# Layer stack: selective scan, tanh mixing, attention variants and gated experts

A Trainium2 kernel in raw Bass, and a series of changes to it. Each change is traced through the code, then its result is given.

The kernel keeps `hid` and `res` in SBUF and runs eight phases over them, one batch row after another, with a `barrier()` between parts. Each engine has one semaphore that every `op` raises by 1; `step` also waits for its own count, and `Engine.wait` emits nothing for a point that is `None` or already covered by `seen`. PSUM banks pass from PE to V and A through `Ring`, whose `take` waits on the point given to `release`; in the chunk loop of `phase_M`, banks 4 to 7 pass through `yfree` instead. In `phase_M`, `chunk_front(i + 1)` is issued ahead of `chunk_back(i)`: the front fills two-slot buffers by the parity of the chunk, and the back goes through the single buffers `zz`, `yy` and `state`. TensorE completes matmuls, transposes included, in program order, as the Trainium skill states in "TensorE: Matmul & The Clock Gate".

## The inputs

The reference program's inputs, by name, type and shape:

~~~text
L0_attn_a_hidden_states: float32 [2, 2048, 128]
L0_attn_a_router_w: float32 [128, 4]
L0_attn_a_router_b: float32 [4]
L0_attn_a_ln_g: float32 [4, 128]
L0_attn_a_ln_b: float32 [4, 128]
L0_attn_a_m_win: float32 [128, 512]
L0_attn_a_m_conv: float32 [4, 256]
L0_attn_a_m_alog: float32 [256]
L0_attn_a_m_wbc: float32 [256, 128]
L0_attn_a_m_wdt: float32 [256]
L0_attn_a_m_dtb: float32 [256]
L0_attn_a_m_dskip: float32 [256]
L0_attn_a_m_wout: float32 [256, 128]
L0_attn_a_tc_theta: float32 []
L0_attn_a_tc_w: float32 [128, 128]
L0_attn_a_tc_b: float32 [128]
L0_attn_a_w_q: float32 [128, 128]
L0_attn_a_w_k: float32 [128, 128]
L0_attn_a_w_v: float32 [128, 128]
L0_attn_a_w_o: float32 [128, 128]
L0_attn_a_wlam_conv: float32 [4, 128]
L0_attn_a_moe_wg: float32 [128, 8]
L0_attn_a_moe_w1: float32 [8, 128, 512]
L0_attn_a_moe_b1: float32 [8, 512]
L0_attn_a_moe_w2: float32 [8, 512, 128]
L0_attn_a_moe_b2: float32 [8, 128]
L0_attn_b_W_q: float32 [128, 128]
L0_attn_b_b_q: float32 [128]
L0_attn_b_W_k: float32 [128, 128]
L0_attn_b_b_k: float32 [128]
L0_attn_b_W_v: float32 [128, 128]
L0_attn_b_b_v: float32 [128]
L0_attn_b_W_o: float32 [128, 128]
L0_attn_b_b_o: float32 [128]
L0_ffn_Wq: float32 [128, 1024]
L0_ffn_bq: float32 [1024]
L0_ffn_Wk: float32 [128, 1024]
L0_ffn_bk: float32 [1024]
L0_ffn_Wv: float32 [128, 1024]
L0_ffn_bv: float32 [1024]
L0_ffn_Wr: float32 [128, 16]
L0_ffn_br: float32 [16]
L0_ffn_Wo: float32 [256, 128]
L0_ffn_bo: float32 [128]
~~~

## The kernel

This version passes the check below. Parts that the changes do not touch are left out, as marked.

~~~python
from contextlib import ExitStack
import numpy as np
import concourse.bass as bass
from concourse import mybir
from concourse.alu_op_type import AluOpType as ALU
F32, BF16, I32 = mybir.dt.float32, mybir.dt.bfloat16, mybir.dt.int32
ACT = mybir.ActivationFunctionType
X = mybir.AxisListType.X
P = 128
D = 128
BANK = 512
NEG_LOG = 7
class Engine:
    def __init__(self, queue, sem):
        self.q, self.sem, self.count, self.seen = queue, sem, 0, {}
    def op(self, ins):
        ins.then_inc(self.sem, 1)
        self.count += 1
        return (self.sem, self.count)
    def step(self, ins):
        point = self.op(ins)
        self.wait(point)
        return point
    def now(self):
        return (self.sem, self.count)
    def wait(self, *points):
        for p in points:
            if p is None or p[1] <= 0 or self.seen.get(p[0].name, 0) >= p[1]:
                continue
            self.q.wait_ge(p[0], p[1])
            self.seen[p[0].name] = p[1]
class Loads:
    def __init__(self, engine, sem):
        self.e, self.sem, self.count = engine, sem, 0
    def start(self, dst, src):
        self.e.q.dma_start(dst, src).then_inc(self.sem, 16)
        self.count += 16
        return (self.sem, self.count)
    def now(self):
        return (self.sem, self.count)
class Ring:
    def __init__(self, pe, groups):
        self.pe, self.groups, self.free, self.at = pe, groups, [None] * len(groups), 0
    def take(self):
        k = self.at
        self.at = (k + 1) % len(self.groups)
        self.pe.wait(self.free[k])
        return k, self.groups[k]
    def release(self, k, point):
        self.free[k] = point
def wide(ap, dim, n):
    shape = list(ap.shape)
    shape[dim] = n
    return ap.broadcast_to(shape)
def level_masks():
    s, t = np.arange(P)[:, None], np.arange(P)[None, :]
    sums, pairs = np.zeros((P, 9, P), np.float32), np.zeros((P, NEG_LOG, P), np.float32)
    for l in range(NEG_LOG):
        h = 1 << l
        same = (s // (2 * h)) == (t // (2 * h))
        s2, t2 = (s % (2 * h)) >= h, (t % (2 * h)) >= h
        sums[:, l] = same & ((~t2 & ~s2 & (s > t)) | (t2 & s2 & (s <= t)))
        pairs[:, l] = same & ~s2 & t2
    sums[:, 7] = s > t
    sums[:, 8] = s <= t
    return sums, pairs
def constants():
    sums, pairs = level_masks()
    h, o = np.arange(16)[:, None], np.arange(16)[None, :]
    before = (o < h).astype(np.float32).reshape(1, 256)
    return {
        "c_ident": np.eye(P, dtype=np.float32),
        "c_sums": sums,
        "c_pairs": pairs,
        "c_before": np.repeat(before, P, 0),
        "c_index": np.repeat(np.arange(16, dtype=np.float32)[None], P, 0),
        "c_before8": np.repeat((np.arange(8)[None] < np.arange(8)[:, None]).astype(np.float32).reshape(1, 64), P, 0),
    }
def build(nc, a, out, shape, phases=("H", "M", "T", "C", "D", "E", "F", "E2")):
    NB, S, _ = shape
    NT = S // P
    R = NB * NT
    ctx = ExitStack()
    with ctx:
        sem = lambda n: ctx.enter_context(nc.semaphore(n))
        PE, V, A, G = (Engine(q, sem(n)) for q, n in
                       ((nc.tensor, "pe_done"), (nc.vector, "dve_done"), (nc.scalar, "act_done"),
                        (nc.gpsimd, "pool_done")))
        SP = Engine(nc.sync, sem("sp_done"))
        engines = (PE, V, A, G, SP)
        loads = []
        def new_loads(name, engine=None):
            l = Loads(engine or SP, sem(name))
            loads.append(l)
            return l
        def barrier():
            points = [e.now() for e in engines] + [l.now() for l in loads]
            for e in engines:
                e.wait(*points)
        def sb(stack, name, shp, dt=F32):
            return stack.enter_context(nc.sbuf_tensor(name, shp, dt))
        psum = ctx.enter_context(nc.psum_tensor("psum", [P, 8, BANK], F32))
        bank = lambda k: psum[:, k, :]
        def bcast(ap, n):
            return wide(ap.rearrange("(o n) -> o n", o=1), 0, n)
# ... lines 106 to 108 left out
        PAD = 4
# ... lines 110 to 131 left out
        V.step(nc.vector.tensor_copy(identb[:, :], ident[:, :]))
        def layernorm(src, dst, b, eps, j=None):
            t0 = b * NT
            for i in range(NT):
# ... lines 136 to 152 left out
            return V.now()
        def to_channels(ring, src, ready, n=NT, dst=None, off=PAD):
            dst = chan if dst is None else dst
            PE.wait(ready)
# ... lines 157 to 203 left out
        def phase_M():
            DI = a["m_conv"].shape[1]
            N = a["m_wbc"].shape[1] // 2
            C2 = DI // P
            CK = a["m_conv"].shape[0]
            with ExitStack() as st:
# ... lines 210 to 255 left out
                for b in range(NB):
# ... lines 257 to 302 left out
                    def chunk_front(i):
                        s = i % 2
                        k, (bk,) = misc.take()
                        for c in range(C2):
                            last = nc.tensor.transpose(bank(bk)[:, c * P:(c + 1) * P], xz[:, i, c * P:(c + 1) * P], ident[:, :])
                        A.wait(PE.op(last), pt.get(("pe_back", i - 2)), pt.get(("bc_read", i - 2)))
                        xr = A.op(nc.scalar.copy(xT[:, s], bank(bk)[:, 0:C2 * P].rearrange("p (c t) -> p c t", c=C2)))
                        misc.release(k, xr)
# ... lines 311 to 319 left out
                        A.op(nc.scalar.copy(bctok[:, s, :], bank(bk)[:, 0:2 * N]))
                        bcr = A.op(nc.scalar.copy(bct[:, s], bank(bk)[0:N, P:3 * P].rearrange("p (c t) -> p c t", c=2)))
                        misc.release(k, bcr)
                        PE.wait(bcr)
                        for j in range(5):
                            kd, (bd,) = dring.take()
                            for h in range(2):
                                if 2 * j + h < 9:
                                    last = nc.tensor.matmul(bank(bd)[:, h * DI:(h + 1) * DI], sums[:, 2 * j + h, :], dta[:, i, :],
                                                            start=True, stop=True)
                                else:
                                    last = nc.tensor.matmul(bank(bd)[0:N, h * DI:(h + 1) * DI], ones[:, 0:N], dta[:, i, :],
                                                            start=True, stop=True)
                            A.wait(PE.op(last), pt.get(("z_read", i - 2)), pt.get(("state", i - 2)))
                            if j < 4:
                                p = A.op(nc.scalar.activation(dec[:, s, 2 * j:2 * j + 2, :],
                                                              bank(bd).rearrange("p (l n) -> p l n", l=2), ACT.Exp))
                            else:
                                A.op(nc.scalar.activation(dec[:, s, 8, :], bank(bd)[:, 0:DI], ACT.Exp))
                                p = A.op(nc.scalar.activation(total[:, s, :], bank(bd)[0:N, DI:2 * DI], ACT.Exp))
                            dring.release(kd, p)
                            if j == 3:
                                early = p
                        k, (bk,) = misc.take()
                        gp = PE.op(nc.tensor.matmul(bank(bk)[:, 0:P], bct[:, s, 0, :], bct[:, s, 1, :], start=True, stop=True))
                        V.wait(gp, pt.get(("pe_back", i - 2)))
                        p = V.op(nc.vector.tensor_tensor(gm[:, s], wide(bank(bk)[:, 0:P].rearrange("p (o n) -> p o n", o=1), 1, NEG_LOG),
                                                         pairs[:, :, :], ALU.mult))
                        misc.release(k, p)
                        V.wait(bcr, pt.get(("bc_read", i - 1)))
                        V.op(nc.vector.tensor_tensor_reduce(gjunk[:, :], bctok[:, s, 0:N], bctok[:, s, N:2 * N], 1.0, 0.0,
                                                            ALU.mult, ALU.add, gtt[:, s, :]))
                        pt["bc_read", i] = V.now()
                        V.wait(early)
                        pt["val", i] = V.op(nc.vector.tensor_tensor(val[:, s], dec[:, s, 0:8, :],
                                                                    wide(dtx[:, i:i + 1, :], 1, 8), ALU.mult))
                        G.wait(pt.get(("y_read", i - 2)))
                        G.op(nc.gpsimd.tensor_tensor(skip[:, s, :], xz[:, i, 0:DI], dskip[:, :], ALU.mult))
                        pt["skip", i] = G.now()
                        pt["decays", i] = A.now()
                    def chunk_back(i):
                        s = i % 2
                        PE.wait(pt["val", i], yfree[0], pt.get(("state", i - 1)))
                        for l in range(NEG_LOG):
                            nc.tensor.matmul(bank(4 + l // 2)[:, (l % 2) * DI:(l % 2 + 1) * DI], gm[:, s, l, :], val[:, s, l, :],
                                             start=True, stop=True)
                        yp = PE.op(nc.tensor.matmul(bank(7)[:, DI:2 * DI], bct[:, s, 1, :], state[:, :], start=True, stop=True))
                        k, (bk,) = misc.take()
                        hp = PE.op(nc.tensor.matmul(bank(bk)[0:N, 0:DI], bctok[:, s, 0:N], val[:, s, 7, :], start=True, stop=True))
                        pt["pe_back", i] = hp
                        V.wait(yp, pt["decays", i], pt.get(("y_read", i - 1)))
                        V.op(nc.vector.tensor_tensor(zz[:, 0:7, :], psum[:, 4:8, :].rearrange("p b (l n) -> p (b l) n", l=2)[:, 0:7, :],
                                                     dec[:, s, 0:7, :], ALU.mult))
                        V.op(nc.vector.tensor_tensor(zz[:, 7, :], bank(7)[:, DI:2 * DI], dec[:, s, 8, :], ALU.mult))
                        yfree[0] = pt["z_read", i] = V.now()
                        V.step(nc.vector.tensor_tensor(state[:, :], state[:, :], total[:, s, :], ALU.mult))
                        V.wait(hp)
                        p = V.op(nc.vector.tensor_tensor(state[:, :], state[:, :], bank(bk)[0:N, 0:DI], ALU.add))
                        pt["state", i] = p
                        misc.release(k, p)
                        V.wait(pt["z_read", i], pt.get(("y_turned", i - 1)))
                        V.op(nc.vector.tensor_reduce(yy[:, :], zz[:, :, :].rearrange("p l n -> p n l"), X, ALU.add))
                        V.wait(pt["skip", i])
                        V.step(nc.vector.scalar_tensor_tensor(skip[:, s, :], dtx[:, i, :], gtt[:, s, :], skip[:, s, :], ALU.mult, ALU.add))
                        V.step(nc.vector.tensor_tensor(yy[:, :], yy[:, :], skip[:, s, :], ALU.add))
                        p = V.step(nc.vector.tensor_tensor(yy[:, :], yy[:, :], xz[:, i, DI:2 * DI], ALU.mult))
                        pt["y_read", i] = p
                        PE.wait(p)
                        k, (bk,) = misc.take()
                        for c in range(C2):
                            last = nc.tensor.transpose(bank(bk)[:, c * P:(c + 1) * P], yy[:, c * P:(c + 1) * P], ident[:, :])
                        tp = PE.op(last)
                        pt["y_turned", i] = tp
                        A.wait(tp)
                        yr = A.op(nc.scalar.copy(yT[:, :, :], bank(bk)[:, 0:C2 * P].rearrange("p (c t) -> p c t", c=C2)))
                        misc.release(k, yr)
                        PE.wait(yr)
                        k, (bk,) = misc.take()
                        for c in range(C2):
                            last = nc.tensor.matmul(bank(bk)[:, 0:D], yT[:, c, :], wout[:, c, :], start=(c == 0), stop=(c == C2 - 1))
                        op = PE.op(last)
                        V.wait(op)
                        A.wait(op)
                        h = hid[:, b * NT + i, :]
                        p = V.op(nc.vector.scalar_tensor_tensor(h, bank(bk)[:, 0:D], mask[:, b, 0:1], h, ALU.mult, ALU.add))
                        misc.release(k, p)
                    chunk_front(0)
                    for i in range(NT):
                        if i + 1 < NT:
                            chunk_front(i + 1)
                        chunk_back(i)
                    barrier()
        def phase_T():
            with ExitStack() as st:
# ... lines 414 to 419 left out
                mixed = sb(st, "tc_mixed", [P, NT, D])
                ld = new_loads("tc_loads")
                ld.start(w[:, :], a["tc_w"])
                ld.start(bias[:, :], a["tc_b"].rearrange("(o n) -> o n", o=1))
                ld.start(th[:, :], wide(a["tc_theta"].rearrange("(o n) -> o n", o=1), 0, P))
                V.wait(ld.now()); PE.wait(ld.now())
                BIG = float(1.5 * 2 ** 23)
# ... lines 427 to 439 left out
                for b in range(NB):
                    ring = Ring(PE, [(k,) for k in range(8)])
                    done = to_channels(ring, norm, layernorm(hid, norm[:, :, :], b, 1e-6, 1))
                    PE.wait(*done)
                    for g in range(NT // 4):
                        k, (bk,) = ring.take()
                        for q in range(4):
                            o = bank(bk)[:, q * D:(q + 1) * D]
                            nc.tensor.matmul(o, chan[:, PAD + (4 * g + q) * P:PAD + (4 * g + q + 1) * P], w[:, :], start=True, stop=False)
                            last = nc.tensor.matmul(o, ones[0:1, :], bias[:, :], start=False, stop=True)
                        A.wait(PE.op(last))
                        p = A.op(nc.scalar.activation(tanh[:, 4 * g:4 * g + 4, :], bank(bk).rearrange("p (q n) -> p q n", q=4), ACT.Tanh))
                        ring.release(k, p)
                    V.step(nc.vector.tensor_scalar(mixed[:, :, :], norm[:, :, :], cs[:, 0:1], None, ALU.mult))
                    V.wait(A.now())
                    V.step(nc.vector.scalar_tensor_tensor(mixed[:, :, :], tanh[:, :, :], cs[:, 1:2], mixed[:, :, :], ALU.mult, ALU.add))
                    h = hid[:, b * NT:(b + 1) * NT, :]
                    V.step(nc.vector.scalar_tensor_tensor(h, mixed[:, :, :], mask[:, b, 1:2], h, ALU.mult, ALU.add))
                    barrier()
        NG, HD, NH, ROWS = 9, 8, 16, 96
        def phase_C():
            B2 = S // 2
            CT = B2 // P
            HB = NH // 4
            with ExitStack() as st:
                wqkv = sb(st, "w_qkv", [P, 3 * D])
                wo = sb(st, "w_o", [P, D])
                cw = sb(st, "wlam_conv", [P, 4])
                ld = new_loads("wlam_loads")
                for j, n in enumerate(("w_q", "w_k", "w_v")):
                    ld.start(wqkv[:, j * D:(j + 1) * D], a[n])
                ld.start(wo[:, :], a["w_o"])
                with nc.allow_non_contiguous_dma("4 taps a channel"):
                    ld.start(cw[:, :], a["wlam_conv"].rearrange("k d -> d k"))
                chs = sb(st, "wl_scaled", [P, S])
                aT = sb(st, "wl_sum", [P, B2])
                dT = sb(st, "wl_diff", [P, B2])
                qf = sb(st, "wl_q", [P, 2, 2 * D])
                pr = [sb(st, f"wl_part{n}", [P, 2, 2 * D], F32 if n == 0 else BF16) for n in range(3)]
                uq = sb(st, "wl_q_rows", [P, CT, NH, ROWS], BF16)
                uk = sb(st, "wl_k_rows", [P, CT, NH, ROWS], BF16)
                qT = sb(st, "wl_qT", [ROWS, 4, B2], BF16)
# ... lines 482 to 489 left out
                oT = sb(st, "wl_oT2", [P, B2])
                yp = sb(st, "wl_y", [P, S + 4])
                cv = sb(st, "wl_cv", [P, S])
                for e in (PE, V, A, G):
                    e.wait(ld.now())
                V.op(nc.vector.memset(vp[:, :, :, :], 0.0))
                V.op(nc.vector.memset(yp[:, :], 0.0))
                G.op(nc.gpsimd.memset(uq[:, :, :, NG * HD:ROWS], 0.0))
                G.op(nc.gpsimd.memset(uk[:, :, :, NG * HD:ROWS], 0.0))
                V.wait(V.now()); G.wait(G.now())
                V.op(nc.vector.memset(vp[:, :, :, HD:HD + 1], 1.0))
                G.op(nc.gpsimd.memset(uk[:, :, :, NG * HD:NG * HD + 3], 1.0))
                for b in range(NB):
                    ring = Ring(PE, [(k,) for k in range(8)])
                    done = to_channels(ring, norm, layernorm(hid, norm[:, :, :], b, 1e-6, 2))
                    V.wait(*done)
                    INV = 0.7071067811865476
                    V.step(nc.vector.tensor_scalar(chs[:, :], chan[:, PAD:PAD + S], INV, None, ALU.mult))
                    eo = chs[:, :].rearrange("p (t e) -> p t e", e=2)
                    V.op(nc.vector.tensor_tensor(aT[:, :], eo[:, :, 0], eo[:, :, 1], ALU.add))
                    PE.wait(V.now())
                    V.op(nc.vector.tensor_tensor(dT[:, :], eo[:, :, 0], eo[:, :, 1], ALU.subtract))
                    used = [None, None]
                    for i in range(CT):
                        s = i % 2
                        k, (bk,) = ring.take()
                        A.wait(PE.op(nc.tensor.matmul(bank(bk)[:, 0:3 * D], aT[:, i * P:(i + 1) * P], wqkv[:, :], start=True, stop=True)), used[s])
                        A.op(nc.scalar.copy(qf[:, s, :], bank(bk)[:, 0:2 * D]))
                        p = A.op(nc.scalar.copy(vp[:, i, :, 0:HD], bank(bk)[:, 2 * D:3 * D].rearrange("p (h x) -> p h x", x=HD)))
                        ring.release(k, p)
                        split3(qf[:, s, :], pr[0][:, s, :], pr[1][:, s, :], pr[2][:, s, :], p,
                               [(uq[:, i], 0, True), (uk[:, i], D, False)])
                        used[s] = used_all()
                    if b:
                        G.op(nc.gpsimd.memset(uq[:, :, :, NG * HD:NG * HD + 3], 0.0))
                    barrier()
                    tr = Ring(PE, [(0,), (1,)])
                    sr = Ring(PE, [(2, 3), (4, 5), (6, 7)])
                    rows_done = [None, None]
                    for h in range(NH):
                        s = h % 4
                        PE.wait(G.now(), V.now() if h == 0 else None)
                        head_rows(tr, uq, qT, h, s, CT, rows_done)
                        pts = head_rows(tr, uk, kT, h, s, CT, rows_done)
                        PE.wait(*pts)
                        for i in range(CT):
                            k, bks = sr.take()
                            for j in range(B2 // BANK):
                                last = nc.tensor.matmul(bank(bks[j]), qT[:, s, i * P:(i + 1) * P], kT[:, s, j * BANK:(j + 1) * BANK],
                                                        start=True, stop=True)
# ... lines 540 to 542 left out
                            sr.release(k, p)
                    barrier()
                    mr = NG * HD
                    V.step(nc.vector.tensor_copy(uq[:, :, :, mr], negm[:, :, :]))
                    V.step(nc.vector.tensor_tensor(mrest[:, :, :], negm[:, :, :], uq[:, :, :, mr], ALU.subtract))
                    V.step(nc.vector.tensor_copy(uq[:, :, :, mr + 1], mrest[:, :, :]))
                    V.step(nc.vector.tensor_tensor(mrest[:, :, :], mrest[:, :, :], uq[:, :, :, mr + 1], ALU.subtract))
                    V.step(nc.vector.tensor_copy(uq[:, :, :, mr + 2], mrest[:, :, :]))
                    PE.wait(V.now())
                    tr = Ring(PE, [(0,), (1,)])
                    sr = Ring(PE, [(2, 3), (4, 5)])
                    orr = Ring(PE, [(6, 7)])
                    SC = 1.0 / float(np.sqrt(HD))
# ... lines 556 to 564 left out
                        def av(item):
                            kt, hh, slot, ep = item
                            PE.wait(ep)
                            for j in range(2):
                                last = nc.tensor.matmul(bank((o0, o1)[j])[32 * hh:32 * hh + 32, :], vp[:, kt, 4 * hg + hh, :],
                                                        pe_[:, slot, j * BANK:(j + 1) * BANK], start=(kt == 0), stop=(kt == CT - 1),
                                                        skip_group_check=True, tile_position=(0, 32 * hh))
                            return PE.op(last)
# ... lines 573 to 636 left out
                    barrier()
        def split3(src, rest, hi, mid, ready, targets):
            def spread(g, part, point):
                for e, (dst, c0, q_side) in enumerate(targets):
                    rows = dst[:, :, 0:NG * HD].rearrange("p h (i j x) -> p h i j x", i=3, j=3)
                    src8 = part[:, c0:c0 + D].rearrange("p (h x) -> p h x", x=HD)
                    for c in range(3):
                        o = rows[:, :, g, c, :] if q_side else rows[:, :, c, g, :]
                        if c == 0:
                            A.wait(point)
                            A.op(nc.scalar.copy(o, src8))
                        elif c == 1 or e == 0:
                            G.wait(point)
                            G.op(nc.gpsimd.tensor_copy(o, src8))
                        else:
                            V.wait(point)
                            V.op(nc.vector.tensor_copy(o, src8))
            V.wait(ready)
            p = V.step(nc.vector.tensor_copy(hi, src))
            spread(0, hi, p)
            V.step(nc.vector.tensor_tensor(rest, src, hi, ALU.subtract))
            p = V.step(nc.vector.tensor_copy(mid, rest))
            spread(1, mid, p)
            V.wait(G.now(), A.now())
            p = V.step(nc.vector.tensor_tensor(hi, rest, mid, ALU.subtract))
            spread(2, hi, p)
        def used_all():
            V.wait(G.now())
            V.wait(A.now())
            A.wait(V.now())
            return None
        def head_rows(ring, u, dst, h, s, n, done):
            pts = []
            for g in range(n // 8 if n >= 8 else 1):
# ... lines 671 to 680 left out
        def phase_D():
            E_, _, FF = a["moe_w1"].shape
            FT = FF // P
            with ExitStack() as st:
# ... lines 685 to 708 left out
                for b in range(NB):
# ... lines 710 to 725 left out
                    V.step(nc.vector.tensor_tensor(cmp_[:, :, :], cmp_[:, :, :], eq[:, :, :], ALU.add))
                    V.op(nc.vector.tensor_reduce(gt[:, :, :], sq(cmp_), X, ALU.add))
                    V.step(nc.vector.tensor_reduce(mx[:, :], lg[:, :, :], X, ALU.max))
                    V.step(nc.vector.tensor_scalar(gt[:, :, :], gt[:, :, :], 2.0, None, ALU.is_lt))
                    col = lambda t: wide(t[:, :].rearrange("p (i o) -> p i o", o=1), 2, E_)
                    V.step(nc.vector.tensor_tensor(lg[:, :, :], lg[:, :, :], col(mx), ALU.subtract))
                    A.wait(V.now())
                    p = A.op(nc.scalar.activation(lg[:, :, :], lg[:, :, :], ACT.Exp))
                    V.wait(p)
                    V.step(nc.vector.tensor_tensor(gt[:, :, :], gt[:, :, :], lg[:, :, :], ALU.mult))
                    V.step(nc.vector.tensor_reduce(mx[:, :], gt[:, :, :], X, ALU.add))
                    V.step(nc.vector.reciprocal(mx[:, :], mx[:, :]))
                    V.step(nc.vector.tensor_tensor(gt[:, :, :], gt[:, :, :], col(mx), ALU.mult))
                    V.step(nc.vector.tensor_scalar(gt[:, :, :], gt[:, :, :], mask[:, b, 3:4], None, ALU.mult))
                    barrier()
                    r1 = Ring(PE, [(0,), (1,), (2,), (3,)])
                    r2 = Ring(PE, [(4,), (5,), (6,), (7,)])
                    hread = [None, None]
                    pend = []
                    added = {}
                    def down(item):
                        g, e, s, ready = item
                        PE.wait(ready)
                        k, (bk,) = r2.take()
                        for q in range(4):
                            o = bank(bk)[:, q * D:(q + 1) * D]
                            for f in range(FT):
                                nc.tensor.matmul(o, hbuf[:, s, f, q * P:(q + 1) * P], w2[:, e * FT + f, :], start=(f == 0), stop=False)
                            last = nc.tensor.matmul(o, ones[0:1, :], b2[:, e, :], start=False, stop=True)
                        p = PE.op(last)
                        V.wait(p)
                        for q in range(4):
                            t = 4 * g + q
                            h = hid[:, b * NT + t, :]
                            V.wait(added.get(t))
                            v = added[t] = V.op(nc.vector.scalar_tensor_tensor(h, bank(bk)[:, q * D:(q + 1) * D], gt[:, t, e:e + 1], h, ALU.mult, ALU.add))
                        r2.release(k, v)
                        return p
                    n = 0
                    for g in range(NT // 4):
                        for e in range(E_):
                            s = n % 2
                            n += 1
                            for f in range(FT):
                                k, (bk,) = r1.take()
                                p = PE.op(nc.tensor.matmul(bank(bk), w1[:, e, f * P:(f + 1) * P],
                                                           chan[:, PAD + g * BANK:PAD + (g + 1) * BANK], start=True, stop=True))
                                A.wait(p, hread[s])
                                p = A.op(nc.scalar.activation(hbuf[:, s, f, :], bank(bk), ACT.Gelu_apprx_tanh,
                                                              bias=b1[:, e * FT + f:e * FT + f + 1]))
                                r1.release(k, p)
                            pend.append((g, e, s, p))
                            if len(pend) > 1:
                                it = pend.pop(0)
                                hread[it[2]] = down(it)
                    while pend:
                        down(pend.pop(0))
                    barrier()
                    x = res[:, b * NT:(b + 1) * NT, :]
                    V.step(nc.vector.tensor_tensor(x, x, hid[:, b * NT:(b + 1) * NT, :], ALU.add))
                    barrier()
        def phase_E(tag):
            NHE, HDE, NA = 16, 64, 4
            with ExitStack() as st:
# ... lines 790 to 831 left out
                for b in range(NB):
# ... lines 833 to 864 left out
                    V.step(nc.vector.tensor_copy(idi[:, :], idf[:, :]))
                    SP.wait(V.now())
                    SP.wait(PE.now())
                    for j in range(NA):
                        hsel = nc.sync.value_load(idi[0:1, j:j + 1], min_val=0, max_val=NHE - 1)
# ... lines 870 to 892 left out
                    SC = 1.0 / float(np.sqrt(HDE))
                    for j in range(NA):
                        ring = Ring(PE, [(k,) for k in range(8)])
                        for g in range(S // BANK):
                            for n in range(2):
# ... lines 898 to 907 left out
                                mid = V.step(nc.vector.tensor_copy(parts[:, 1, :], q32[:, n, :]))
                                A.wait(mid); G.wait(mid)
                                if n == 0:
                                    A.op(nc.scalar.copy(qhh[:, cs], parts[:, 0, :]))
# ... lines 912 to 926 left out
                        def front(i):
# ... lines 928 to 930 left out
                            for hf in range(2):
                                k, bks = sr.take()
                                for jj in range(2):
# ... lines 934 to 937 left out
                                    last = nc.tensor.matmul(bank(bks[jj]), qhl[:, qs], klh[:, cs], start=False, stop=True)
                                V.wait(PE.op(last), pt.get(("exp", i - 2)))
                                V.op(nc.vector.tensor_reduce(m2[:, s, hf:hf + 1], psum[:, bks[0]:bks[0] + 2, :].rearrange("p b n -> p (b n)"), X, ALU.max))
                                ks.append((k, bks))
                            V.wait(V.now())
                            V.step(nc.vector.tensor_reduce(nm[:, s:s + 1], m2[:, s, :], X, ALU.max))
                            V.step(nc.vector.tensor_scalar(nm[:, s:s + 1], nm[:, s:s + 1], -SC, None, ALU.mult))
                            A.wait(V.now(), pt.get(("turned", i - 2)))
                            for hf in range(2):
                                k, bks = ks[hf]
# ... lines 948 to 952 left out
                        def back(i):
                            s = i % 2
                            PE.wait(pt["exp", i])
                            for g in range(NT // 4):
# ... lines 957 to 960 left out
                                e = A if g % 2 else V
                                e.wait(p, pt.get(("av", i - 2)))
                                o = pT[:, s, 4 * g:4 * g + 4, :].rearrange("p q n -> p (q n)")
                                c = A.op(nc.scalar.copy(o, bank(bk))) if g % 2 else V.op(nc.vector.tensor_copy(o, bank(bk)))
# ... lines 965 to 971 left out
                            pt["av", i] = p
                            V.wait(p, pt.get(("proj", i - 2)))
                            c = V.op(nc.vector.tensor_copy(oT[:, s, :], bank(bk)[0:HDE, 0:P]))
                            orr.release(k, c)
# ... lines 976 to 990 left out
        def phase_F():
            HID = a["W_q"].shape[1]
            with ExitStack() as st:
# ... lines 994 to 1024 left out
                SCALE = float(1.0 / np.sqrt(np.float32(HID)))
                rows_done = [None, None]
                for b in range(NB):
# ... lines 1028 to 1034 left out
                    def prep(i):
                        s = i % 2
                        k, (bk,) = tr.take()
                        p = PE.op(nc.tensor.matmul(bank(bk)[:, 0:3 * HID], chan[:, PAD + i * P:PAD + (i + 1) * P], w[:, :], start=True, stop=True))
                        V.wait(p, pt.get(("split", i - 2)), pt.get(("turned", i - 2)))
                        V.op(nc.vector.tensor_tensor(qf[:, s, :], bank(bk)[:, 0:2 * HID], bias[:, 0:2, :].rearrange("p n h -> p (n h)"), ALU.add))
                        p = V.op(nc.vector.tensor_tensor(vf[:, s, :], bank(bk)[:, 2 * HID:3 * HID], bias[:, 2, :], ALU.add))
# ... lines 1042 to 1045 left out
                        V.step(nc.vector.tensor_reduce(dg[:, s, :], dj[:, :].rearrange("p (h x) -> p h x", x=HD), X, ALU.add))
                        G.wait(pt.get(("turned", i - 2))); A.wait(pt.get(("turned", i - 2)))
                        split3(qf[:, s, :], pr[0][:, s, :], pr[1][:, s, :], pr[2][:, s, :], p, [(uq[:, s], 0, True), (uk[:, s], HID, False)])
                        split = (G.now(), V.now(), A.now())
                        used_all()
                        PE.wait(*split)
                        for u, dst in ((uq, qT), (uk, kT)):
                            for g in range(2):
# ... lines 1054 to 1057 left out
                                p = PE.op(last)
                                A.wait(p, pt.get(("scored", i - 2)))
                                c = A.op(nc.scalar.copy(dst[:, s, g * 8 * P:(g + 1) * 8 * P], bvw))
                                tr.release(k, c)
                        pt["turned", i] = p
                        pt["rows", i] = c
                    def score(i, jb, hf):
# ... lines 1065 to 1072 left out
                        p = V.op(nc.vector.tensor_reduce(mh[:, s, jb, hf:hf + 1], blk, X, ALU.max, negate=True))
                        A.wait(p, junked[-3] if len(junked) > 2 else None)
                        p = A.op(nc.scalar.activation(junk[:, len(junked) % 3, :], blk, ACT.Exp, bias=mh[:, s, jb, hf:hf + 1],
                                                      accum_out=sh[:, s, jb, hf:hf + 1]))
                        junked.append(p)
                        sr.release(k, p)
                    def close(i):
# ... lines 1080 to 1092 left out
                        V.step(nc.vector.tensor_tensor(mm[:, :], mm[:, :], dg[:, s, :], ALU.mult))
                        p = V.step(nc.vector.tensor_tensor(ov[:, :].rearrange("p (h x) -> p h x", x=HD), vf[:, s, :].rearrange("p (h x) -> p h x", x=HD),
                                                       wide(mm[:, :].rearrange("p (h o) -> p h o", o=1), 2, HD), ALU.mult))
                        PE.wait(p)
                        k, (bk,) = tr.take()
# ... lines 1098 to 1109 left out
                    prep(0)
                    for i in range(NT):
                        PE.wait(pt["rows", i])
                        for jb in range(NH):
                            for hf in range(2):
                                score(i, jb, hf)
                            if jb == 4 and i >= 1:
                                close(i - 1)
                            if jb == 10 and i + 1 < NT:
                                prep(i + 1)
                    close(NT - 1)
                    barrier()
        run = {"H": phase_H, "M": phase_M, "T": phase_T, "C": phase_C, "D": phase_D,
               "E": lambda: phase_E("_1"), "F": phase_F, "E2": lambda: phase_E("_2")}
        for ph in phases:
            run[ph]()
        store = new_loads("store")
        barrier()
        store.start(out.rearrange("b (i p) d -> p (b i) d", p=P), res[:, :, :])
        SP.wait(store.now())
def kernel(**inputs):
    import concourse.bacc as bacc
    from concourse.bass_utils import run_bass_kernel_spmd
    nc = bacc.Bacc("TRN2", target_bir_lowering=False, num_devices=1)
    arrays, aps = {}, {}
    for name, value in {**inputs, **constants()}.items():
        short = name.replace("L0_attn_a_", "").replace("L0_attn_b_", "").replace("L0_ffn_", "")
        v = np.ascontiguousarray(value)
        if v.ndim == 0:
            v = v.reshape(1)
        arrays["in_" + short] = v
        aps[short] = nc.dram_tensor("in_" + short, v.shape, mybir.dt.from_np(v.dtype), kind="ExternalInput").ap()
    shape = inputs["L0_attn_a_hidden_states"].shape
    out = nc.dram_tensor("out", shape, F32, kind="ExternalOutput").ap()
    build(nc, aps, out, shape)
    r = run_bass_kernel_spmd(nc, [arrays], core_ids=[0])
    return r.results[0]["out"]
~~~

## The check

Each version is built for the chip and then run in the instruction-level simulator with its race detector on. The run must end, and the outputs must be finite and agree with the reference within bounds. A version can fail by a data race (a PSUM bank conflict among them), a semaphore race, a deadlock, NaN or inf, wrong values, a read of memory that it has not written, or a refusal by the build. The simulator fills memory that was never written with NaN and refuses most reads of bytes that still belong to an earlier tile.

## Change 1, to the kernel above

~~~diff
--- before.py
+++ after.py
@@ -389,7 +389,7 @@
                         for c in range(C2):
                             last = nc.tensor.transpose(bank(bk)[:, c * P:(c + 1) * P], yy[:, c * P:(c + 1) * P], ident[:, :])
                         tp = PE.op(last)
-                        pt["y_turned", i] = tp
+                        V.wait(tp)
                         A.wait(tp)
                         yr = A.op(nc.scalar.copy(yT[:, :, :], bank(bk)[:, 0:C2 * P].rearrange("p (c t) -> p c t", c=C2)))
                         misc.release(k, yr)
@@ -457,6 +457,15 @@
                     V.step(nc.vector.scalar_tensor_tensor(h, mixed[:, :, :], mask[:, b, 1:2], h, ALU.mult, ALU.add))
                     barrier()
         NG, HD, NH, ROWS = 9, 8, 16, 96
+        def split_rows(src, dst, t, q_side, parts):
+            r1, hi, mid = parts
+            s3 = src.rearrange("p (h x) -> p h x", x=HD)
+            def spread(g, part):
+                rows = dst[:, :, 0:NG * HD].rearrange("p h (i j x) -> p h i j x", i=3, j=3)
+                for c in range(3):
+                    o = rows[:, :, g, c, :] if q_side else rows[:, :, c, g, :]
+                    G.op(nc.gpsimd.tensor_copy(o, part.rearrange("p (h x) -> p h x", x=HD)))
+            return spread
         def phase_C():
             B2 = S // 2
             CT = B2 // P
~~~

The change replaces the recording of pt["y_turned", i] with an immediate V.wait(tp), and adds a function split_rows. Two things are to be checked: whether the transposes that read yy in one chunk are complete before the next chunk's tensor_reduce rewrites yy, and whether PE can reach tp without needing any V op that is queued behind V.wait(tp).

PE reads `yy` in the `C2` transposes, and `tp = PE.op(last)` puts the increment on the last of them. TensorE completes them in program order, so `pe_done` at `tp` means that all have read `yy`. `V.wait(tp)` now stands in V's queue ahead of V's next op, the `scalar_tensor_tensor` into `h`, and the next chunk's `tensor_reduce` into `yy` is behind that op. The old lookup `pt.get(("y_turned", i - 1))` returns `None`, which `Engine.wait` passes over. The rewrite of `yy` stays behind the transposes.

On its way to `tp`, PE meets `PE.wait(p)`, with `p` the product step on `yy` that V has already done, and `misc.take()`, whose point was stored by an earlier `release`. Each such point was returned by an op emitted before `V.wait(tp)`. V points among them precede that wait in V's own queue, and A points rest on waits for points emitted earlier still. No circle closes. `split_rows` is only defined; the diff adds no call of this new name.

Verdict: it passes the check.

Result: the version passed the check.

## Change 2, to the kernel above

~~~diff
--- before.py
+++ after.py
@@ -377,7 +377,6 @@
                         p = V.op(nc.vector.tensor_tensor(state[:, :], state[:, :], bank(bk)[0:N, 0:DI], ALU.add))
                         pt["state", i] = p
                         misc.release(k, p)
-                        V.wait(pt["z_read", i], pt.get(("y_turned", i - 1)))
                         V.op(nc.vector.tensor_reduce(yy[:, :], zz[:, :, :].rearrange("p l n -> p n l"), X, ALU.add))
                         V.wait(pt["skip", i])
                         V.step(nc.vector.scalar_tensor_tensor(skip[:, s, :], dtx[:, i, :], gtt[:, s, :], skip[:, s, :], ALU.mult, ALU.add))
~~~

The change removes the V.wait on pt["z_read", i] and on the previous chunk's y_turned that stood before the tensor_reduce into yy. Two things are to be checked: whether both writes of zz are complete before the tensor_reduce reads it, and whether the previous chunk's transposes have finished reading yy before the tensor_reduce rewrites it.

V writes `zz` with two `V.op` calls; call their counts n+1 and n+2, so `pt["z_read", i]` is n+2. The next V instruction is the `V.step` that multiplies `state` by `total`, count n+3, and `step` makes V wait until `dve_done` reaches n+3. The Trainium skill's "VectorE: DVE Perf Modes" says that the drain after each op does not make a same-engine read after a write safe and that a semaphore does; this step supplies one. The removed wait for n+2 was below `seen` and emitted nothing. Both writes are complete when the `tensor_reduce` starts.

In the previous chunk the transposes of `yy` end at `tp`, count m on `pe_done`. The output matmuls follow, and `op = PE.op(last)` is m+1. `V.wait(op)` precedes the `scalar_tensor_tensor` into `h`, so V passes m+1, and with it m, before it reaches any op of the next `chunk_back`. For `i` = 0 the lookup gave `None`, and the `barrier()` that ends a batch orders the one before. `yy` is free when it is rewritten.

Verdict: it passes the check.

Result: the version passed the check.

## Change 3, on top of change 1

~~~diff
--- before.py
+++ after.py
@@ -346,7 +346,7 @@
                         p = V.op(nc.vector.tensor_tensor(gm[:, s], wide(bank(bk)[:, 0:P].rearrange("p (o n) -> p o n", o=1), 1, NEG_LOG),
                                                          pairs[:, :, :], ALU.mult))
                         misc.release(k, p)
-                        V.wait(bcr, pt.get(("bc_read", i - 1)))
+                        V.wait(bcr)
                         V.op(nc.vector.tensor_tensor_reduce(gjunk[:, :], bctok[:, s, 0:N], bctok[:, s, N:2 * N], 1.0, 0.0,
                                                             ALU.mult, ALU.add, gtt[:, s, :]))
                         pt["bc_read", i] = V.now()
@@ -367,7 +367,7 @@
                         k, (bk,) = misc.take()
                         hp = PE.op(nc.tensor.matmul(bank(bk)[0:N, 0:DI], bctok[:, s, 0:N], val[:, s, 7, :], start=True, stop=True))
                         pt["pe_back", i] = hp
-                        V.wait(yp, pt["decays", i], pt.get(("y_read", i - 1)))
+                        V.wait(yp, pt["decays", i])
                         V.op(nc.vector.tensor_tensor(zz[:, 0:7, :], psum[:, 4:8, :].rearrange("p b (l n) -> p (b l) n", l=2)[:, 0:7, :],
                                                      dec[:, s, 0:7, :], ALU.mult))
                         V.op(nc.vector.tensor_tensor(zz[:, 7, :], bank(7)[:, DI:2 * DI], dec[:, s, 8, :], ALU.mult))
@@ -377,7 +377,6 @@
                         p = V.op(nc.vector.tensor_tensor(state[:, :], state[:, :], bank(bk)[0:N, 0:DI], ALU.add))
                         pt["state", i] = p
                         misc.release(k, p)
-                        V.wait(pt["z_read", i], pt.get(("y_turned", i - 1)))
                         V.op(nc.vector.tensor_reduce(yy[:, :], zz[:, :, :].rearrange("p l n -> p n l"), X, ALU.add))
                         V.wait(pt["skip", i])
                         V.step(nc.vector.scalar_tensor_tensor(skip[:, s, :], dtx[:, i, :], gtt[:, s, :], skip[:, s, :], ALU.mult, ALU.add))
@@ -1131,7 +1130,19 @@
         run = {"H": phase_H, "M": phase_M, "T": phase_T, "C": phase_C, "D": phase_D,
                "E": lambda: phase_E("_1"), "F": phase_F, "E2": lambda: phase_E("_2")}
         for ph in phases:
-            run[ph]()
+            if ph == "LOADH":
+                l = new_loads("devh")
+                l.start(hid[:, :, :], a["dev_h"].rearrange("b (i p) d -> p (b i) d", p=P))
+                V.wait(V.now()); V.step(nc.vector.memset(mask[:, :, :], 1.0))
+                barrier()
+            elif ph == "STOREH":
+                l = new_loads("devo")
+                barrier()
+                l.start(out.rearrange("b (i p) d -> p (b i) d", p=P), hid[:, :, :])
+                SP.wait(l.now())
+                return
+            else:
+                run[ph]()
         store = new_loads("store")
         barrier()
         store.start(out.rearrange("b (i p) d -> p (b i) d", p=P), res[:, :, :])
~~~

The change drops the bc_read, y_read, z_read and y_turned points from waits of V in phase_M, and adds LOADH and STOREH branches to the phase loop. Two things are to be checked: whether successive tensor_tensor_reduce writes of the single buffer gjunk stay ordered by some remaining wait, and whether accesses to zz and yy stay ordered within and across chunks.

`gjunk` has one buffer, and `chunk_front(0)` and `chunk_front(1)` are issued back to back before any `chunk_back`. V's ops for chunk 0 end with `gm` at count n, the `tensor_tensor_reduce` at n+1 and `val` at n+2. Chunk 1 then brings `V.wait(gp, ...)`, where `pe_back` gives `None`, and `V.wait(bcr)`. `gp` is PE's: the `misc.release(k, p)` it may stand behind carries `gm`, count n. `bcr` is A's, and A's waits on `bc_read` and `state` two chunks back are `None`. The second write of `gjunk` is thus ordered after n, while the first is n+1. The two writes race. The sums go to `gtt[:, s, :]`, slot 0 and then slot 1, so the sums do not overwrite each other; the detector's ordering rule is broken.

`zz` is ordered by the `V.step` on `state` after its writes and the `V.step` on `skip` after its read. `yy` is guarded by `V.wait(tp)`. These hold, and the version falls on `gjunk`.

Verdict: it fails with a data race.

Result: the version failed with a data race.

~~~text
RaceCondition: Single-core race (core 0)
WRITE(m_gjunk) without proper synchronization with prior op WRITE(m_gjunk) which is DVE instruction #233, but this WRITE is only synchronized with DVE instructions through #232.
Prior Instruction I-741 : DVE TENSOR_TENSOR_REDUCE wait:S[act_done]>=43 out=[dt.float32@m_gjunk_set:[[64, 128], [1, 64]], dt.float32@m_gdiag_set:[[2, 128], [1, 1]]] in=[dt.float32@m_bc_set:[[256, 128], [1, 64]], dt.float32@m_bc_set+64:[[256, 128], [1, 64]], 0, 1] isa_opcode=174 verify=True op_name=TENSOR_TENSOR_REDUCE rd1_en=True subdim=0 shape=CustomDveShape.TTSS imm2=0.0 row=1 perf_max=0 stateful=False 
[cut]
~~~

## Change 4, to the kernel above

This one passes the check and is taken as given; some later changes start from it.

~~~diff
--- before.py
+++ after.py
@@ -1122,7 +1122,19 @@
         run = {"H": phase_H, "M": phase_M, "T": phase_T, "C": phase_C, "D": phase_D,
                "E": lambda: phase_E("_1"), "F": phase_F, "E2": lambda: phase_E("_2")}
         for ph in phases:
-            run[ph]()
+            if ph == "LOADH":
+                l = new_loads("devh")
+                l.start(hid[:, :, :], a["dev_h"].rearrange("b (i p) d -> p (b i) d", p=P))
+                V.wait(V.now()); V.step(nc.vector.memset(mask[:, :, :], 1.0))
+                barrier()
+            elif ph == "STOREH":
+                l = new_loads("devo")
+                barrier()
+                l.start(out.rearrange("b (i p) d -> p (b i) d", p=P), hid[:, :, :])
+                SP.wait(l.now())
+                return
+            else:
+                run[ph]()
         store = new_loads("store")
         barrier()
         store.start(out.rearrange("b (i p) d -> p (b i) d", p=P), res[:, :, :])
~~~

## Change 5, to the kernel above

~~~diff
--- before.py
+++ after.py
@@ -367,7 +367,7 @@
                         k, (bk,) = misc.take()
                         hp = PE.op(nc.tensor.matmul(bank(bk)[0:N, 0:DI], bctok[:, s, 0:N], val[:, s, 7, :], start=True, stop=True))
                         pt["pe_back", i] = hp
-                        V.wait(yp, pt["decays", i], pt.get(("y_read", i - 1)))
+                        V.wait(yp, pt["decays", i])
                         V.op(nc.vector.tensor_tensor(zz[:, 0:7, :], psum[:, 4:8, :].rearrange("p b (l n) -> p (b l) n", l=2)[:, 0:7, :],
                                                      dec[:, s, 0:7, :], ALU.mult))
                         V.op(nc.vector.tensor_tensor(zz[:, 7, :], bank(7)[:, DI:2 * DI], dec[:, s, 8, :], ALU.mult))
~~~

The change removes the previous chunk's y_read point from the V.wait that precedes the writes of zz in chunk_back. Two things are to be checked: whether the previous chunk's tensor_reduce has finished reading zz before V rewrites it, and whether the remaining points, yp and pt["decays", i], cover the PSUM banks and the dec slot that these writes read.

In the previous chunk V reads `zz` in the `tensor_reduce` into `yy`; call its count r. The next V op is the `V.step` on `skip[:, s, :]`, count r+1, and V blocks there until `dve_done` is r+1, which takes the increment of r. Two more steps on `yy` follow, and `y_read` is r+3, a count V has already waited for. The removed point was therefore within `seen` and emitted no instruction. The old contents of `zz` have been read before the new writes begin.

The writes read PSUM banks 4 to 7. Seven matmuls fill `bank(4 + l // 2)` in halves of 256 columns, up to the first half of bank 7, and `yp` is the eighth, into `bank(7)[:, DI:2 * DI]`. PE completes them in program order, so `yp` covers all eight halves. `pt["decays", i]` is `A.now()` at the end of `chunk_front(i)`, behind the activations that fill `dec[:, s]`, levels 0 to 8. Both inputs of both writes are complete.

Verdict: it passes the check.

Result: the version passed the check.

## Change 6, on top of change 4

~~~diff
--- before.py
+++ after.py
@@ -367,7 +367,7 @@
                         k, (bk,) = misc.take()
                         hp = PE.op(nc.tensor.matmul(bank(bk)[0:N, 0:DI], bctok[:, s, 0:N], val[:, s, 7, :], start=True, stop=True))
                         pt["pe_back", i] = hp
-                        V.wait(yp, pt["decays", i], pt.get(("y_read", i - 1)))
+                        V.wait(yp, pt["decays", i])
                         V.op(nc.vector.tensor_tensor(zz[:, 0:7, :], psum[:, 4:8, :].rearrange("p b (l n) -> p (b l) n", l=2)[:, 0:7, :],
                                                      dec[:, s, 0:7, :], ALU.mult))
                         V.op(nc.vector.tensor_tensor(zz[:, 7, :], bank(7)[:, DI:2 * DI], dec[:, s, 8, :], ALU.mult))
@@ -377,7 +377,6 @@
                         p = V.op(nc.vector.tensor_tensor(state[:, :], state[:, :], bank(bk)[0:N, 0:DI], ALU.add))
                         pt["state", i] = p
                         misc.release(k, p)
-                        V.wait(pt["z_read", i], pt.get(("y_turned", i - 1)))
                         V.op(nc.vector.tensor_reduce(yy[:, :], zz[:, :, :].rearrange("p l n -> p n l"), X, ALU.add))
                         V.wait(pt["skip", i])
                         V.step(nc.vector.scalar_tensor_tensor(skip[:, s, :], dtx[:, i, :], gtt[:, s, :], skip[:, s, :], ALU.mult, ALU.add))
~~~

The change removes from chunk_back the y_read point before the writes of zz and the whole V.wait on z_read and y_turned before the tensor_reduce. Two things are to be checked: whether the writes of zz and the tensor_reduce that reads it stay ordered in both directions across chunks, and whether the previous chunk's transposes have finished reading yy before it is rewritten.

V's order in one `chunk_back` is: `zz[:, 0:7, :]` at n+1, `zz[:, 7, :]` at n+2, the `V.step` on `state` at n+3, the addition to `state` at n+4, the `tensor_reduce` at n+5, then the `V.step` on `skip` at n+6. The step at n+3 holds V until `dve_done` shows n+3, so both writes are complete before the reduce reads. The step at n+6 holds V until the reduce at n+5 has finished, and the next chunk's writes of `zz` come later in the queue. Both directions are ordered by steps that remain; the removed `z_read` and `y_read` points were already in `seen`.

The transposes read `yy` and end at `tp`. The output matmuls wait for `yr`, the copy that A makes behind `A.wait(tp)`, and end at `op`, the next count on `pe_done`. `V.wait(op)` stands before the update of `h`, so every V op of the following `chunk_back` comes after the transposes. `yy` is not rewritten under them.

Verdict: it passes the check.

Result: the version passed the check.

## Change 7, on top of change 4

This one passes the check and is taken as given; a later change starts from it.

~~~diff
--- before.py
+++ after.py
@@ -457,6 +457,15 @@
                     V.step(nc.vector.scalar_tensor_tensor(h, mixed[:, :, :], mask[:, b, 1:2], h, ALU.mult, ALU.add))
                     barrier()
         NG, HD, NH, ROWS = 9, 8, 16, 96
+        def split_rows(src, dst, t, q_side, parts):
+            r1, hi, mid = parts
+            s3 = src.rearrange("p (h x) -> p h x", x=HD)
+            def spread(g, part):
+                rows = dst[:, :, 0:NG * HD].rearrange("p h (i j x) -> p h i j x", i=3, j=3)
+                for c in range(3):
+                    o = rows[:, :, g, c, :] if q_side else rows[:, :, c, g, :]
+                    G.op(nc.gpsimd.tensor_copy(o, part.rearrange("p (h x) -> p h x", x=HD)))
+            return spread
         def phase_C():
             B2 = S // 2
             CT = B2 // P
~~~

## Change 8, on top of change 1

~~~diff
--- before.py
+++ after.py
@@ -389,7 +389,7 @@
                         for c in range(C2):
                             last = nc.tensor.transpose(bank(bk)[:, c * P:(c + 1) * P], yy[:, c * P:(c + 1) * P], ident[:, :])
                         tp = PE.op(last)
-                        V.wait(tp)
+                        pt["y_turned", i] = tp
                         A.wait(tp)
                         yr = A.op(nc.scalar.copy(yT[:, :, :], bank(bk)[:, 0:C2 * P].rearrange("p (c t) -> p c t", c=C2)))
                         misc.release(k, yr)
~~~

The change replaces the immediate V.wait(tp) in chunk_back with a recording of tp in pt["y_turned", i]. Two things are to be checked: whether the next chunk's V.wait looks up that point before its tensor_reduce rewrites yy, and whether no V op between the transposes and that wait writes yy or otherwise needs tp.

The point is stored as `pt["y_turned", i]`, and the next `chunk_back`, for i+1, asks for `pt.get(("y_turned", i - 1))` with its own index, which is the same key. That `V.wait` stands directly before the `tensor_reduce` into `yy`. Within the same chunk `V.wait(op)` comes earlier still: with `tp` at count m on `pe_done`, `op` is m+1. V has passed m+1 by then, so the lookup finds `seen` already high enough. The rewrite of `yy` is ordered behind the transposes.

Right after the transposes V's first op is the `scalar_tensor_tensor` into `h`. It reads `bank(bk)`, which the output matmuls fill, and `V.wait(op)` is ahead of it. The printed V ops that follow write `gm`, `gjunk`, `gtt`, `val`, `zz` and `state`, and all of them stand behind `op`, hence behind `tp`. The reader of the transposes' own bank is A, which keeps `A.wait(tp)` before its copy to `yT`. V loses nothing by passing `tp` later.

Verdict: it passes the check.

Result: the version passed the check.

## Change 9, on top of change 7

~~~diff
--- before.py
+++ after.py
@@ -367,7 +367,7 @@
                         k, (bk,) = misc.take()
                         hp = PE.op(nc.tensor.matmul(bank(bk)[0:N, 0:DI], bctok[:, s, 0:N], val[:, s, 7, :], start=True, stop=True))
                         pt["pe_back", i] = hp
-                        V.wait(yp, pt["decays", i], pt.get(("y_read", i - 1)))
+                        V.wait(yp, pt["decays", i])
                         V.op(nc.vector.tensor_tensor(zz[:, 0:7, :], psum[:, 4:8, :].rearrange("p b (l n) -> p (b l) n", l=2)[:, 0:7, :],
                                                      dec[:, s, 0:7, :], ALU.mult))
                         V.op(nc.vector.tensor_tensor(zz[:, 7, :], bank(7)[:, DI:2 * DI], dec[:, s, 8, :], ALU.mult))
@@ -377,7 +377,6 @@
                         p = V.op(nc.vector.tensor_tensor(state[:, :], state[:, :], bank(bk)[0:N, 0:DI], ALU.add))
                         pt["state", i] = p
                         misc.release(k, p)
-                        V.wait(pt["z_read", i], pt.get(("y_turned", i - 1)))
                         V.op(nc.vector.tensor_reduce(yy[:, :], zz[:, :, :].rearrange("p l n -> p n l"), X, ALU.add))
                         V.wait(pt["skip", i])
                         V.step(nc.vector.scalar_tensor_tensor(skip[:, s, :], dtx[:, i, :], gtt[:, s, :], skip[:, s, :], ALU.mult, ALU.add))
@@ -389,7 +388,7 @@
                         for c in range(C2):
                             last = nc.tensor.transpose(bank(bk)[:, c * P:(c + 1) * P], yy[:, c * P:(c + 1) * P], ident[:, :])
                         tp = PE.op(last)
-                        pt["y_turned", i] = tp
+                        V.wait(tp)
                         A.wait(tp)
                         yr = A.op(nc.scalar.copy(yT[:, :, :], bank(bk)[:, 0:C2 * P].rearrange("p (c t) -> p c t", c=C2)))
                         misc.release(k, yr)
~~~

The change drops the y_read, z_read and y_turned waits of V in chunk_back, and makes V wait on tp right after the transposes. Two things are to be checked: whether the writes of zz are complete before the tensor_reduce reads it, and read before the next chunk rewrites it, and whether V.wait(tp) keeps yy intact until its transposes end without a circular wait.

The two writes of `zz` are followed by `V.step` on `state`, which holds V until `dve_done` includes both. The `tensor_reduce` comes after that step, so it reads finished data. Its own count is in turn below that of the `V.step` on `skip[:, s, :]`, where V waits again, and the next chunk's writes of `zz` are queued later. The dropped `z_read` and `y_read` points were counts V had already waited for. `zz` is ordered both ways.

`yy` is read by the transposes, whose last one carries `tp`; program order on TensorE makes that count cover the earlier one. `V.wait(tp)` stands before V's update of `h`, so the next `tensor_reduce` into `yy` follows. To reach `tp`, PE needs `p`, the last step on `yy`, and the point in `misc.free`; both come from ops emitted earlier, and V's ops among these sit ahead of `V.wait(tp)` in its queue. A's copy waits on `tp` too and V's wait does not name it. No circle forms.

Verdict: it passes the check.

Result: the version passed the check.

## Change 10, to the kernel above

~~~diff
--- before.py
+++ after.py
@@ -742,7 +742,6 @@
                     r2 = Ring(PE, [(4,), (5,), (6,), (7,)])
                     hread = [None, None]
                     pend = []
-                    added = {}
                     def down(item):
                         g, e, s, ready = item
                         PE.wait(ready)
@@ -757,8 +756,7 @@
                         for q in range(4):
                             t = 4 * g + q
                             h = hid[:, b * NT + t, :]
-                            V.wait(added.get(t))
-                            v = added[t] = V.op(nc.vector.scalar_tensor_tensor(h, bank(bk)[:, q * D:(q + 1) * D], gt[:, t, e:e + 1], h, ALU.mult, ALU.add))
+                            v = V.op(nc.vector.scalar_tensor_tensor(h, bank(bk)[:, q * D:(q + 1) * D], gt[:, t, e:e + 1], h, ALU.mult, ALU.add))
                         r2.release(k, v)
                         return p
                     n = 0
~~~

The change removes the dictionary added and the V.wait on it before each scalar_tensor_tensor that accumulates an expert's output into hid in down. Two things are to be checked: whether one expert's update of a row block of hid is complete before the next expert's update reads that block, and whether the point passed to r2.release still covers all four reads of the bank.

`down` issues four `scalar_tensor_tensor` ops per item, each reading and writing `h`, block `t = 4 * g + q` of `hid`. Items leave `pend` with `e` advancing inside one `g`, so experts 0 and 1 both update blocks 0 to 3. Let V stand at count n after `barrier()`. Expert 0 takes n+1 to n+4, expert 1 takes n+5 to n+8, and n+5 reads the block that n+1 writes. Between them V has `V.wait(p)`, a PE point. PE reached it through `ready`, an A point, and `r2.take()`, where banks 4 and 5 still have `None`; A's own waits are `p` and `hread[s]`, PE points. V's knowledge of itself stays at n, one short of n+1, so this read of `hid` races.

The Trainium skill's "VectorE: DVE Perf Modes" found that one intervening Vector op removed its stale reads, and three stand here, so the detector's rule is what breaks.

`r2.release(k, v)` passes the fourth op's count, which needs all four increments. The bank is covered.

Verdict: it fails with a data race.

Result: the version failed with a data race.

~~~text
RaceCondition: Single-core race (core 0)
READ(hidden) without proper synchronization with prior op WRITE(hidden) which is DVE instruction #1559, but this READ is only synchronized with DVE instructions through #1558.
Prior Instruction I-10196 : DVE TensorScalarPtr wait:S[pe_done]>=1410 out=[dt.float32@hidden_set:[[4096, 128], [1, 128]]] in=[dt.float32@psum_set+2048:[[4096, 128], [1, 128]], dt.float32@moe_gates_set:[[128, 128], [1, 1]], dt.float32@hidden_set:[[4096, 128], [1, 128]]] op0=AluOpType.mult reverse0=False op1=AluOpType.add reverse1=False apply_transpose=False is_tensor_scalar_addr=False is_scalar_tensor_tensor=True is_tensor_tensor_scan=False negate_second_output=False  update:S[dve_done]++1
[cut]
~~~
